# A change to a kernel

A Trainium2 kernel in raw Bass. Each change is traced through the code before it is run; then its result is given, and at the end why.

## The inputs

From the reference program:

~~~python
kernel_name = 'mk_recurrent_d1_jaxref_r4_c4e8fe'
_drawn_inputs = setup_inputs
def setup_inputs(seed: int=0):
    np.random.seed(seed)
    _w = jnp.asarray
    def _L0_attn_setup():
        import jax, jax.numpy as jnp
        import numpy as np
        B, N, E = (4, 1024, 512)
        H_DIM = 512
        HEADS = 16
        DH = H_DIM // HEADS
        LN_EPS = 1e-05
        def _heads(t):
            b, n, _ = t.shape
            return t.reshape(b, n, HEADS, DH).transpose(0, 2, 1, 3)
        def _layernorm(x, g, b):
            mu = jnp.mean(x, axis=-1, keepdims=True)
            var = jnp.mean(jnp.square(x - mu), axis=-1, keepdims=True)
            return (x - mu) * jax.lax.rsqrt(var + LN_EPS) * g + b
        key = jax.random.key(seed)
        ks = jax.random.split(key, 10)
        s = 1.0 / np.sqrt(E)
        so = 1.0 / np.sqrt(H_DIM)
        return {'x': jax.random.normal(ks[0], (B, N, E), jnp.float32), 'Wqk': jax.random.normal(ks[1], (E, H_DIM), jnp.float32) * s, 'bqk': jnp.zeros((H_DIM,), jnp.float32), 'Wv': jax.random.normal(ks[2], (E, H_DIM), jnp.float32) * s, 'bv': jnp.zeros((H_DIM,), jnp.float32), 'Wu': jax.random.normal(ks[3], (E, H_DIM), jnp.float32) * s, 'bu': jnp.zeros((H_DIM,), jnp.float32), 'Wo': jax.random.normal(ks[4], (H_DIM, E), jnp.float32) * so, 'bo': jnp.zeros((E,), jnp.float32), 'ln_g': jnp.ones((H_DIM,), jnp.float32), 'ln_b': jnp.zeros((H_DIM,), jnp.float32)}
    _L0_attn_in = _L0_attn_setup()
    def _L0_ffn_setup():
        import jax, jax.numpy as jnp
        import numpy as np
        DIM_IN = 512
        DIM_HIDDEN = 2048
        key = jax.random.key(seed)
        k_x, k_g, k_u, k_d = jax.random.split(key, 4)
        s_in = 1.0 / np.sqrt(DIM_IN)
        s_hid = 1.0 / np.sqrt(DIM_HIDDEN)
        x = jax.random.normal(k_x, (4, 512, DIM_IN), dtype=jnp.float32)
        w_gate = jax.random.uniform(k_g, (DIM_HIDDEN, DIM_IN), jnp.float32, -s_in, s_in)
        w_up = jax.random.uniform(k_u, (DIM_HIDDEN, DIM_IN), jnp.float32, -s_in, s_in)
        w_down = jax.random.uniform(k_d, (DIM_IN, DIM_HIDDEN), jnp.float32, -s_hid, s_hid)
        return {'x': x, 'w_gate': w_gate, 'w_up': w_up, 'w_down': w_down}
    _L0_ffn_in = _L0_ffn_setup()
    _d = {'L0_attn_x': _L0_attn_in['x'], 'L0_attn_Wqk': _L0_attn_in['Wqk'], 'L0_attn_bqk': _L0_attn_in['bqk'], 'L0_attn_Wv': _L0_attn_in['Wv'], 'L0_attn_bv': _L0_attn_in['bv'], 'L0_attn_Wu': _L0_attn_in['Wu'], 'L0_attn_bu': _L0_attn_in['bu'], 'L0_attn_Wo': _L0_attn_in['Wo'], 'L0_attn_bo': _L0_attn_in['bo'], 'L0_attn_ln_g': _L0_attn_in['ln_g'], 'L0_attn_ln_b': _L0_attn_in['ln_b'], 'L0_ffn_w_gate': _L0_ffn_in['w_gate'], 'L0_ffn_w_up': _L0_ffn_in['w_up'], 'L0_ffn_w_down': _L0_ffn_in['w_down']}
    _x0 = _d['L0_attn_x']
    _d['L0_attn_x'] = jax.random.normal(jax.random.fold_in(jax.random.key(seed), 1), (1, 2048, 512), dtype=_x0.dtype)
    del _x0
    return _d
def setup_inputs(seed=0):
    import zlib
    import numpy as np
    out = dict(_drawn_inputs(seed))
    spreads = {'L0_attn_bqk': (0.0, 0.458),
     'L0_attn_bv': (0.0, 0.569),
     'L0_attn_bu': (0.0, 0.8),
     'L0_attn_bo': (0.0, 0.8),
     'L0_attn_ln_g': (1.0, 0.6),
     'L0_attn_ln_b': (0.0, 0.8)}
    factors = {}
    for name, (base, spread) in spreads.items():
        noise = np.random.default_rng([zlib.crc32(name.encode()), seed]).standard_normal(out[name].shape)
        drawn = base * np.exp(spread * noise) if base else spread * noise
        out[name] = jnp.asarray(drawn.astype(out[name].dtype))
    for name, factor in factors.items():
        out[name] = (out[name] * factor).astype(out[name].dtype)
    return out
~~~

## The kernel

This version passes the check below. Parts that the changes do not touch are left out, as marked.

~~~python
from contextlib import ExitStack
import numpy as np
import concourse.bass as bass
from concourse import mybir
from concourse.alu_op_type import AluOpType as ALU
ACT = mybir.ActivationFunctionType
F32 = mybir.dt.float32
F32R = mybir.dt.float32r
P = 128
TILE = 512
EPS = 1e-5
WARM_UP = (10, 1, 6)
DH = 32
A11, A12, A22, S1, S2, S3, S4 = range(7)
T2, T3, T1, T4 = range(4)
N_PROD = 7
BLOCK_11, BLOCK_12, BLOCK_21, BLOCK_22 = range(4)
def build(nc, x, xT, w_in, w_down, w_v, w_o, bqk, bu, bo, ln_g, ln_b, bv, outT):
    N, D = x.shape
    NT = N // TILE
    NB = TILE // P
    NK = D // P
    NCP = w_down.shape[0]
    NG = w_in.shape[0]
    OP = 2 * P
    SLOT = N_PROD * OP
    assert D == TILE and NT == 4 and NB == 4 and NK == 4 and NG == 2 * NCP + 4
    K0, U0, GATE0 = 0, 2, 4
    LAST = 2 * NG - 1
    ctx = ExitStack()
    with ctx:
        def sb(name, shape, dt=F32):
            return ctx.enter_context(nc.sbuf_tensor(name, shape, dt))
        def sem(name):
            return ctx.enter_context(nc.semaphore(name))
        def scratch(name, shape):
            return nc.dram_tensor(name, shape, F32).ap()
        q_dram = scratch("q_dram", (NT, P, NK, TILE))
        turn_dram = scratch("turn_dram", (2 * NT, P // DH, P, TILE))
        u_dram = scratch("u_dram", (NT, P, NK, TILE))
        y_dram = scratch("y_dram", (NT, P, NK, TILE))
        g_dram = scratch("g_dram", (2, P, NK, TILE))
        rows_dram = scratch("rows_dram", (2, 2, TILE))
        ops_dram = scratch("ops_dram", (NG, 2, P, SLOT))
        wd_dram = scratch("wd_dram", (2, P, 2 * TILE))
        seven_dram = scratch("seven_dram", (NCP - 1, P, 2, N_PROD, OP))
        xb_hi = [sb(f"xb{j}_hi", [P, NK, TILE], F32R) for j in range(2)]
        xb_lo = [sb(f"xb{j}_lo", [P, NK, TILE], F32R) for j in range(2)]
        xt_hi = sb("xt_hi", [P, 8, TILE], F32R)
        xt_lo = sb("xt_lo", [P, 8, TILE], F32R)
        wop_hi = sb("wop_hi", [P, 2 * SLOT], F32R)
        wop_lo = sb("wop_lo", [P, 2 * SLOT], F32R)
        wd = sb("wd", [P, 4 * TILE], F32R)
        t4 = sb("t4", [P, 2, TILE], F32R)
        h_hi = sb("h_hi", [P, 4, TILE], F32R)
        h_lo = sb("h_lo", [P, 4, TILE], F32R)
        raw = sb("raw", [P, 4, TILE])
        raw_down = sb("raw_down", [P, 2, TILE])
        wsum = sb("wsum", [P, 4, OP])
        u2 = sb("u2", [P, TILE])
        u3 = sb("u3", [P, TILE])
        g = sb("g", [P, 4, TILE])
        hb = sb("hb", [P, 4, TILE])
        f = sb("f", [P, 8, TILE])
        ra = sb("ra", [P, 8, TILE])
        rb = sb("rb", [P, 8, TILE])
        kvblk = sb("kvblk", [P, NK, P])
        cols = sb("cols", [P, 5, NK])
        ident = sb("ident", [P, P])
        stats = sb("stats", [P, 2, NB, 6])
        moments = sb("moments", [P, 2, NB, 2])
        shift = sb("shift", [P, 2, NB])
        veps = sb("veps", [P, 2, NB])
        rstd = sb("rstd", [P, 2, NB])
        half = sb("half", [P, NB])
        BQK, BU, BO, LNG, LNB = range(5)
        banks = ctx.enter_context(nc.psum_tensor("bank", [P, 8, TILE], F32))
        bank = [banks[:, b, :] for b in range(8)]
        BA, BB, BC, BD = range(4)
        consts_loaded = sem("consts_loaded")
        bv_loaded = sem("bv_loaded")
        x_loaded = [[sem(f"x{j}_loaded{b}") for b in range(NB)] for j in range(2)]
        w_loaded = [sem(f"w_loaded{j}") for j in range(2)]
        d_loaded = sem("d_loaded")
        q_loaded = sem("q_loaded")
        u_loaded = sem("u_loaded")
        y_loaded = [sem(f"y_loaded{t}") for t in range(3)]
        g_loaded = [sem(f"g_loaded{t}") for t in range(2)]
        xt_loaded = [sem(f"xt_loaded{t}") for t in range(NT)]
        xt_ready = [sem(f"xt_ready{j}") for j in range(2)]
        rows_stored = sem("rows_stored")
        rows_loaded = sem("rows_loaded")
        wo_loaded = sem("wo_loaded")
        ops_stored = [sem(f"ops_stored{j}") for j in range(2)]
        wd_stored = sem("wd_stored")
        ds_stored = sem("ds_stored")
        ops_loaded = [[sem(f"ops_loaded{j}_{n}") for n in range(4)] for j in range(2)]
        wd_loaded = sem("wd_loaded")
        wd_rest_loaded = sem("wd_rest_loaded")
        q_stored = [sem(f"q_stored{j}") for j in range(2)]
        u_stored = [sem(f"u_stored{j}") for j in range(2)]
        g_stored = sem("g_stored")
        y_stored = sem("y_stored")
        out_stored = sem("out_stored")
        ident_zeroed = sem("ident_zeroed")
        ident_ready = sem("ident_ready")
        ln_stats = sem("ln_stats")
        ln_moments = sem("ln_moments")
        ln_veps = sem("ln_veps")
        half_ready = sem("half_ready")
        ln_rstd = sem("ln_rstd")
        ln_shift = sem("ln_shift")
        x_normal = sem("x_normal")
        z_normal = sem("z_normal")
        tr_ready = sem("tr_ready")
        x_copied = sem("x_copied")
        x_applied = sem("x_applied")
        wv_split_dve = sem("wv_split_dve")
        x_hi = sem("x_hi")
        x_split = sem("x_split")
        t_sum_dve = sem("t_sum_dve")
        t_sum_pool = sem("t_sum_pool")
        t_hi = sem("t_hi")
        t_split = sem("t_split")
        v_ready = sem("v_ready")
        v_biased = sem("v_biased")
        v_done = sem("v_done")
        s_sum = sem("s_sum")
        w_hi = sem("w_hi")
        w_split = sem("w_split")
        d_hi = sem("d_hi")
        d_split = sem("d_split")
        ds_sum = sem("ds_sum")
        ds_hi = sem("ds_hi")
        ds_split = sem("ds_split")
        ht_sum = sem("ht_sum")
        ht_sum_dve = sem("ht_sum_dve")
        ht_hi = sem("ht_hi")
        ht_split = sem("ht_split")
        ht_split_dve = sem("ht_split_dve")
        f_final = sem("f_final")
        prod_done = sem("prod_done")
        p1_done = sem("p1_done")
        u2_done = sem("u2_done")
        u3_done = sem("u3_done")
        c11_done = sem("c11_done")
        c22_done = sem("c22_done")
        c21_done = sem("c21_done")
        c12_done = sem("c12_done")
        k_shut = sem("k_shut")
        k_exp = sem("k_exp")
        k_done = sem("k_done")
        k_turned = sem("k_turned")
        k_turn_stored = sem("k_turn_stored")
        k_turn_loaded = [sem(f"k_turn_loaded{t}") for t in range(NT)]
        kv_ready = sem("kv_ready")
        kv_added = sem("kv_added")
        u_done = sem("u_done")
        gate_done = sem("gate_done")
        h_done = sem("h_done")
        h_rounded = sem("h_rounded")
        h_split = sem("h_split")
        f_ready = sem("f_ready")
        f_added = sem("f_added")
        g_done = sem("g_done")
        o_ready = sem("o_ready")
        zt_ready = sem("zt_ready")
        zg_done = sem("zg_done")
        y_done = sem("y_done")
        y_hi = sem("y_hi")
        y_split = sem("y_split")
        y_split_pool = sem("y_split_pool")
        wo_hi = sem("wo_hi")
        wo_split = sem("wo_split")
        s_ready = sem("s_ready")
        s_taken = sem("s_taken")
        out_done_pool = sem("out_done_pool")
        out_done_dve = sem("out_done_dve")
        block = ctx.enter_context(nc.Block())
        def f32(ap):
            return ap.bitcast(F32)
        def nat(i):
            return half_of(f if i < 2 else rb, i % 2)
        def v_home(t):
            return half_of(f if t < 2 else ra, t % 2)
        def knat_home(t):
            return half_of(ra if t < 2 else f, t % 2)
        def bv_home(p):
            return (hb[:, 0, :], u3[:, :])[p]
        def x_row(i, n):
            return nat(i)[:, n, :]
        def half_of(region, j):
            return region[:, 4 * j:4 * j + 4, :]
        def two(region, o):
            return region[:, 2 * o:2 * o + 2, :]
        def ring(gamma):
            return gamma + 1 + gamma // NG
        def v_ring(p):
            return (NG + 1) * p
        def parts(r, n):
            return 4 * r + n + (r > 0) + (r > NG + 1)
        def splits(r, n):
            return parts(r, n) - (r > 0)
        def raw_loads(r):
            return r // 2 + 1 + (r % 2 == 1 or r > NG + 1)
        def wop(tensor, gamma, op, n=1):
            place = (0, 1, 6, 2, 3, 4, 5)[op] if ring(gamma) % 2 == 0 else (1, 2, 0, 3, 4, 5, 6)[op]
            at = (ring(gamma) % 2) * SLOT + place * OP
            return tensor[:, at:at + n * OP]
        def wv_of(tensor, p, k, columns=slice(0, TILE)):
            at = k * TILE if p == 0 else 2 * SLOT - (k + 1) * TILE
            return tensor[:, at + columns.start:at + columns.stop]
        V_PIECES = [[(0, slice(0, TILE)), (1, slice(0, TILE)), (2, slice(0, TILE)), (3, own), (3, spill)]
                    for own, spill in ((slice(0, OP), slice(OP, TILE)), (slice(OP, TILE), slice(0, OP)))]
        def raw_slot(r):
            return raw[:, 2 * (r % 2):2 * (r % 2) + 2, :]
        def raw_of(gamma):
            return raw_slot(ring(gamma))
        def raw_v(p, k):
            return raw_slot(v_ring(p) + k // 2)[:, k % 2, :]
        PART_OPS = ((A11, 2, 0), (S1, 2, 2), (S3, 2, 4), (A22, 1, 6))
        def part_of(tensor, gamma, n):
            op, ops, _ = PART_OPS[n]
            return wop(tensor, gamma, op, ops)
        def part_in_dram(j, lo, n):
            _, ops, at = PART_OPS[n]
            return ops_dram[j][lo][:, at * OP:(at + ops) * OP]
        def by_seven(C):
            return NCP <= C < 2 * NCP - 1
        def sevens(C):
            return min(max(C - NCP, 0), NCP - 1)
        def sums(C, n):
            return 8 * C + 6 * sevens(C) + n
        def h_parts(C, n):
            return 4 * C - sevens(C) + n
        def drained(C, i):
            return sums(C, (12, 11, 13, 14)[i] if by_seven(C) else NK + i + 1)
        def wd_plain(lo, u):
            return wd[:, (2 * lo + u) * TILE:(2 * lo + u + 1) * TILE]
        def wd_block(lo, op):
            return wd_sevens()[:, lo, op, :]
        def wd_sevens():
            return wd[:, 0:2 * N_PROD * P].rearrange("p (l a n) -> p l a n", l=2, a=N_PROD)
        def ds_stage(tensors):
            return tensors[1][:, 0:2, :].rearrange("p a n -> p (a n)")
        def h_operand(lo, op):
            return {"B11": (h_hi, h_lo)[lo][:, BLOCK_11, :], "B21": (h_hi, h_lo)[lo][:, BLOCK_21, :],
                    "B22": (h_hi, h_lo)[lo][:, BLOCK_22, :], T1: (h_hi, h_lo)[lo][:, BLOCK_12, :],
                    T3: (xb_hi, xb_lo)[lo][1][:, 0, :], T2: (xb_hi, xb_lo)[lo][1][:, 1, :],
                    T4: t4[:, lo, :]}[op]
        def h_sum(op):
            return hb[:, {T1: BLOCK_11, T3: BLOCK_12, T2: BLOCK_22, T4: BLOCK_21}[op], :]
        H_SUMS = (T1, T3, T2, T4)
        def op_of(xb, xt, o):
            return (xb[0][:, 0:2, :], two(xt, T2), two(xt, T3), two(xt, T1), xb[0][:, 2:4, :], two(xt, T4),
                    xb[1][:, 2:4, :])[o]
        def y_part(xb, xt, t):
            return (xt[:, 0:4, :], xb[0], xb[1], xt[:, 4:8, :])[t]
        def wo_of(tensor, k):
            return tensor[:, k * TILE:(k + 1) * TILE]
        def y_fp32(t):
            return (None, half_of(raw, 0), half_of(ra, 0), half_of(ra, 1))[t]
        def y_block(t, m):
            if t > 0:
                return y_fp32(t)[:, m, :]
            return raw_down[:, m, :] if m < 2 else wsum[:, 2 * m - 4:2 * m - 2, :].rearrange("p a n -> p (a n)")
        def gate_of(t):
            return (half_of(g, 0), half_of(rb, 0), half_of(f, 0), half_of(f, 1))[t]
        def residual(t):
            return (half_of(hb, 0), half_of(rb, 1), half_of(g, 0), half_of(raw, 0))[t]
        def group(p, j):
            return NG * p + j
        def gate(p, c):
            return NG * p + GATE0 + 2 * c
        def up(p, c):
            return gate(p, c) + 1
        def kv_bank(t):
            return 4 + t % 2
        def s_bank(t, m):
            return (4 if t == 2 else 0) + m
        def copied(i, b):
            return NB * i + b + 1
        def tokens_of(two_blocks):
            return two_blocks.rearrange("p k (b n) -> p k b n", b=NB)
        def transposed_x1(o):
            return banks[:, 0:NB, 2 * o * P:2 * (o + 1) * P].rearrange("p b (k n) -> p k b n", k=2)
        def prods(gamma, n=N_PROD):
            return N_PROD * gamma + n
        @block.sync
        def _(sp):
            def load_half_wv(r, n):
                sp.dma_start(raw_slot(r + n), w_v[:, 2 * n:2 * n + 2, :]).then_inc(w_loaded[(r + n) % 2], 16)
            def load_x(i, blocks=range(NB)):
                for b in blocks:
                    sp.dma_start(nat(i)[:, b, :], x[i * TILE + b * P:i * TILE + (b + 1) * P, :])\
                      .then_inc(x_loaded[i % 2][b], 16)
            def load_x_spread(i):
                spread = x[i * TILE:(i + 1) * TILE, :].rearrange("(p b) d -> p b d", b=NB)
                for b in range(NB):
                    sp.dma_start(nat(i)[:, b, :], spread[:, b, :]).then_inc(x_loaded[i % 2][b], 16)
            def load_wv_again():
                r = v_ring(1)
                for n in range(2):
                    sp.wait_ge(w_split, splits(r - 2 + n, 4))
                    load_half_wv(r, n)
            def store_ops(gamma):
                for n in range(4):
                    sp.wait_ge(w_split, splits(ring(gamma), n + 1))
                    for lo, tensor in enumerate((wop_hi, wop_lo)):
                        sp.dma_start(part_in_dram(gamma, lo, n), f32(part_of(tensor, gamma, n)))\
                          .then_inc(ops_stored[gamma % 2], 16)
            def load_ops(gamma, which=(1, 0, 3, 2)):
                if gamma > LAST:
                    return
                j = gamma % NG
                for n in which:
                    if j == K0 + 1 or j == K0 and n == 3:
                        sp.wait_ge(v_ready, 2 * NB * 2)
                    else:
                        sp.wait_ge(prod_done, prods(gamma - (1 if j == K0 else 2), (5, 4, 7, 6)[n]))
                    if j <= K0 + 1:
                        sp.wait_ge(ops_stored[(NG - 1 - j) % 2], 16 * 8 * (NG // 2))
                    for lo, tensor in enumerate((wop_hi, wop_lo)):
                        sp.dma_start(f32(part_of(tensor, gamma, n)), part_in_dram(j, lo, n))\
                          .then_inc(ops_loaded[j % 2][n], 16)
            def store_wd(c):
                sp.wait_ge(d_split, 2 * (c + 1))
                for lo in range(2):
                    if c == NCP - 1:
                        sp.dma_start(wd_dram[lo], f32(wd[:, 2 * lo * TILE:2 * (lo + 1) * TILE])).then_inc(wd_stored, 16)
                        continue
                    sp.dma_start(seven_dram[c][:, lo, A11, :], f32(wd_plain(lo, 0)[:, 0:OP])).then_inc(wd_stored, 16)
                    sp.dma_start(seven_dram[c][:, lo, A12:A22 + 1, :].rearrange("p a n -> p (a n)"),
                                 f32(wd_plain(lo, 1))).then_inc(wd_stored, 16)
            def store_ds(c):
                sp.wait_ge(ds_split, 2 * (c + 1))
                for lo, tensors in enumerate((xb_hi, xb_lo)):
                    sp.dma_start(seven_dram[c][:, lo, S1:S4 + 1, :].rearrange("p a n -> p (a n)"), f32(ds_stage(tensors)))\
                      .then_inc(ds_stored, 16)
            def load_sevens(c, g_, first, last, loaded):
                columns = slice(g_ * P, (g_ + 1) * P)
                if first == A11 and last == S4:
                    sp.dma_start(f32(wd[:, 0:2 * N_PROD * P]).rearrange("p (a n) -> p a n", n=P),
                                 seven_dram[c].rearrange("p l a n -> p (l a) n")[:, :, columns]).then_inc(loaded, 16)
                    return
                for lo in range(2):
                    sp.dma_start(f32(wd_sevens()[:, lo, first:last + 1, :]), seven_dram[c][:, lo, first:last + 1, columns])\
                      .then_inc(loaded, 16)
            def load_wd(c):
                sp.wait_ge(f_ready, sums(NCP + c, 0))
                if c == NCP - 1:
                    for lo in range(2):
                        sp.dma_start(f32(wd[:, 2 * lo * TILE:2 * (lo + 1) * TILE]), wd_dram[lo]).then_inc(wd_loaded, 16)
                    return
                if c == 0:
                    sp.wait_ge(wd_stored, 64 * (NCP - 1) + 32)
                    sp.wait_ge(ds_stored, 32 * (NCP - 1))
                load_sevens(c, 0, A11, S4, wd_loaded)
            def load_wd_second(c):
                sp.wait_ge(f_ready, sums(NCP + c, 4))
                load_sevens(c, 1, A11, A11, wd_loaded)
                load_sevens(c, 1, S1, S3, wd_loaded)
                sp.wait_ge(f_ready, sums(NCP + c, N_PROD))
                load_sevens(c, 1, A12, A22, wd_rest_loaded)
                load_sevens(c, 1, S4, S4, wd_rest_loaded)
            def load_raw(gamma):
                r = ring(gamma)
                sp.wait_ge(w_split, splits(r, 0) if gamma == 0 else splits(r - 2, 4))
                if gamma == K0 + 1:
                    sp.wait_ge(wv_split_dve, 1)
                sp.dma_start(raw_of(gamma), w_in[gamma % NG]).then_inc(w_loaded[r % 2], 16)
            def load_down(c):
                if c >= 1:
                    sp.wait_ge(d_split, 2 * c)
                    sp.wait_ge(ds_split, 2 * c)
                sp.dma_start(raw_down[:, :, :], w_down[c]).then_inc(d_loaded, 16)
            def store_q(p):
                sp.wait_ge(k_done, 8 * (p + 1))
                for j in range(2):
                    sp.dma_start(q_dram[2 * p + j], half_of(rb, j)).then_inc(q_stored[j], 16)
            def store_u(p, g_):
                sp.wait_ge(u_done, 6 * p + 3 * (g_ + 1))
                sp.wait_ge(c11_done, group(p, U0 + g_) + 1)
                for j in range(2):
                    sp.dma_start(u_dram[2 * p + j][:, 2 * g_:2 * g_ + 2, :], (hb, g)[g_][:, j::2, :])\
                      .then_inc(u_stored[g_], 16)
            def turn_store(n, region, stored):
                sp.dma_start(turn_dram[n].rearrange("g p x -> p g x"), region).then_inc(stored, 16)
            def turn_load(n, region, loaded):
                for g_ in range(P // DH):
                    own = slice(g_ * DH, (g_ + 1) * DH)
                    sp.dma_start(region[own, :, :], turn_dram[n][g_].rearrange("(g p) x -> p g x", p=DH)).then_inc(loaded, 16)
            def turn_store_k(t):
                sp.wait_ge(k_turned, NK * (t + 1))
                turn_store(t, knat_home(t), k_turn_stored)
            def turn_load_k(t):
                sp.wait_ge(k_turn_stored, 16 * (t + 1))
                turn_load(t, knat_home(t), k_turn_loaded[t])
            def store_rows(i):
                sp.wait_ge(ln_shift, NB * i)
                for n, rows in enumerate((rstd, shift)):
                    sp.dma_start(rows_dram[i % 2][n].rearrange("(p b) -> p b", b=NB), rows[:, i % 2, :]).then_inc(rows_stored, 16)
            def load_rows(i):
                sp.wait_ge(rows_stored, 32 * (i - 1))
                for n in range(2):
                    sp.dma_start(x_row(i, n), rows_dram[i % 2][n].partition_broadcast(P)).then_inc(rows_loaded, 16)
            def load_bv(p):
                sp.dma_start(bv_home(p), bv.partition_broadcast(P)).then_inc(bv_loaded, 16)
            load_x(0, range(0, 2))
            load_half_wv(0, 0)
            load_half_wv(0, 1)
            load_x(0, range(2, NB))
            load_x(1, range(0, 2))
            load_bv(0)
            load_x(1, range(2, NB))
            for dst, src in ((cols[:, BQK, :], bqk), (cols[:, BU, :], bu),
                             (cols[:, BO, :], bo), (cols[:, LNG, :], ln_g), (cols[:, LNB, :], ln_b)):
                sp.dma_start(dst, src).then_inc(consts_loaded, 16)
            load_raw(group(0, K0))
            load_raw(group(0, K0 + 1))
            load_down(0)
            def next_weights(gamma):
                if gamma < NG:
                    load_raw(gamma)
                    store_ops(gamma - 2)
                else:
                    load_ops(gamma)
            for p in range(2):
                next_weights(group(p, U0))
                if p == 1:
                    sp.wait_ge(g_done, 8)
                    for j in range(2):
                        sp.dma_start(g_dram[j], half_of(f, j)).then_inc(g_stored, 16)
                next_weights(group(p, U0 + 1))
                next_weights(gate(p, 0))
                store_q(p)
                store_u(p, 0)
                turn_store_k(2 * p)
                next_weights(up(p, 0))
                store_u(p, 1)
                if p == 0:
                    next_weights(gate(0, 1))
                turn_load_k(2 * p)
                turn_store_k(2 * p + 1)
                for c in range(NCP):
                    if p == 0 and c >= 1:
                        if c in (3, 5):
                            store_rows(c // 2 + 1)
                        store_ds(c - 1)
                        load_down(c)
                        if c in (3, 5):
                            load_rows(c // 2 + 1)
                    if p == 0 and c < NCP - 1:
                        next_weights(up(0, c + 1))
                        if c == 0:
                            turn_load_k(1)
                        if c < NCP - 2:
                            next_weights(gate(0, c + 2))
                        else:
                            store_ops(gate(0, c + 1))
                        store_wd(c)
                    elif p == 0:
                        load_wv_again()
                        store_ops(up(0, c))
                        load_ops(group(1, K0), (1, 0))
                        sp.wait_ge(c22_done, up(0, c) + 1)
                        load_bv(1)
                        load_ops(group(1, K0), (3, 2))
                        load_ops(group(1, K0 + 1))
                        store_wd(c)
                        load_wd(0)
                    elif c < NCP - 1:
                        next_weights(gate(1, c + 1))
                        if c == 0:
                            turn_load_k(NT - 1)
                    if p == 1 and c >= 1:
                        load_wd_second(c - 1)
                        load_wd(c)
                    if p == 0 and c == 1:
                        sp.wait_ge(kv_added, 1 + 2)
                        for j in range(2):
                            sp.wait_ge(q_stored[j], 16)
                        load_x_spread(2)
                        load_x_spread(3)
                        for j in range(2):
                            sp.dma_start(half_of(ra, j), xT[:, :, (2 + j) * TILE:(3 + j) * TILE]).then_inc(xt_ready[j], 16)
                    s = c // 2
                    if p == 1 and c % 2 == 0 and 2 <= c <= 6:
                        sp.wait_ge(o_ready, NB * s)
                        sp.dma_start(half_of(ra, 0), q_dram[s]).then_inc(q_loaded, 16)
                    if p == 1 and c == 4:
                        sp.wait_ge(w_split, splits(v_ring(1), 5))
                        sp.dma_start(raw[:, :, :], w_o).then_inc(wo_loaded, 16)
                    if p == 1 and c == 1:
                        sp.wait_ge(kv_added, 1 + NT)
                        sp.dma_start(half_of(ra, 1), u_dram[0]).then_inc(u_loaded, 16)
                    if p == 1 and c % 2 == 1 and c >= 3:
                        sp.wait_ge(y_stored, 16 * s)
                        sp.dma_start(half_of(ra, 1), u_dram[s]).then_inc(u_loaded, 16)
                    if p == 1 and c == 3:
                        sp.dma_start(raw_down[:, :, :], y_dram[0][:, 0:2, :]).then_inc(y_loaded[0], 16)
                        sp.dma_start(wsum[:, :, :].rearrange("p a n -> p (a n)"),
                                     y_dram[0][:, 2:4, :].rearrange("p a n -> p (a n)")).then_inc(y_loaded[0], 16)
                    if p == 1 and c < NCP - 1:
                        load_ops(up(p, c + 1))
                    if p == 1 and c == 0:
                        sp.wait_ge(kv_added, NT)
                        for j in range(2):
                            sp.wait_ge(q_stored[j], 32)
                            sp.wait_ge(u_stored[j], 64)
                        sp.dma_start(half_of(ra, 0), q_dram[0]).then_inc(q_loaded, 16)
                    if p == 1 and c % 2 == 0 and 2 <= c <= 6:
                        sp.wait_ge(y_done, NK * s)
                        sp.dma_start(y_dram[s - 1], half_of(ra, 1)).then_inc(y_stored, 16)
            sp.wait_ge(h_done, 3 * 2 * NCP)
            sp.wait_ge(c11_done, LAST + 1)
            sp.wait_ge(g_stored, 32)
            sp.dma_start(gate_of(0), g_dram[0]).then_inc(g_loaded[0], 16)
            sp.wait_ge(y_split, NK)
            sp.dma_start(y_fp32(2), y_dram[2]).then_inc(y_loaded[2], 16)
            sp.wait_ge(wo_split, NK)
            sp.dma_start(y_fp32(1), y_dram[1]).then_inc(y_loaded[1], 16)
            sp.wait_ge(h_split, h_parts(2 * NCP - 1, 4))
            sp.dma_start(residual(0), xT[:, :, 0:TILE]).then_inc(xt_loaded[0], 16)
            def store_out(t, m, done, n):
                sp.wait_ge(done, n)
                sp.dma_start(outT[:, m, t * TILE:(t + 1) * TILE], residual(t)[:, m, :]).then_inc(out_stored, 16)
            for m in range(NK):
                store_out(0, m, out_done_pool, m + 1)
            sp.wait_ge(zt_ready, NK * NT)
            sp.dma_start(gate_of(1), g_dram[1]).then_inc(g_loaded[1], 16)
            sp.wait_ge(y_done, NK * NT)
            sp.dma_start(residual(1), xT[:, :, TILE:2 * TILE]).then_inc(xt_loaded[1], 16)
            sp.wait_ge(out_done_pool, NK)
            sp.dma_start(residual(2), xT[:, :, 2 * TILE:3 * TILE]).then_inc(xt_loaded[2], 16)
            sp.wait_ge(y_split_pool, NK)
            sp.dma_start(residual(3), xT[:, :, 3 * TILE:4 * TILE]).then_inc(xt_loaded[3], 16)
            for t in range(1, NT - 1):
                for m in range(NK):
                    store_out(t, m, out_done_pool, NK * t + m + 1)
            for m in range(NK):
                store_out(NT - 1, m, out_done_dve, m + 1)
            sp.wait_ge(out_stored, 16 * NK * NT)
        @block.gpsimd
        def _(pool):
            def power(n, blocks=slice(0, NB)):
                pool.wait_ge(ln_veps, NB * n + blocks.stop)
                pool.tensor_tensor(rstd[:, n % 2, blocks], veps[:, n % 2, blocks], half[:, blocks], ALU.pow)\
                    .then_inc(ln_rstd, blocks.stop - blocks.start)
            def weight_sums(gamma):
                c0, c1 = raw_of(gamma)[:, 0, :], raw_of(gamma)[:, 1, :]
                pool.wait_ge(w_loaded[ring(gamma) % 2], 16 * raw_loads(ring(gamma)))
                if gamma >= 1:
                    pool.wait_ge(w_split, splits(ring(gamma - 1), 3))
                    pool.wait_ge(ds_split, 2 * min(max((gamma - gate(0, 0) - 1) // 2, 0), NCP - 1))
                pool.tensor_tensor(wsum[:, 0, :], c1[:, 0:OP], c1[:, OP:2 * OP], ALU.add).then_inc(s_sum, 1)
                pool.tensor_tensor(wsum[:, 2, :], c0[:, 0:OP], c1[:, 0:OP], ALU.subtract).then_inc(s_sum, 1)
                pool.wait_ge(s_sum, 4 * gamma + 1)
                pool.tensor_tensor(wsum[:, 1, :], wsum[:, 0, :], c0[:, 0:OP], ALU.subtract).then_inc(s_sum, 1)
                pool.wait_ge(s_sum, 4 * gamma + 3)
                pool.tensor_tensor(wsum[:, 3, :], c0[:, OP:2 * OP], wsum[:, 1, :], ALU.subtract).then_inc(s_sum, 1)
            def weight_los(gamma, which=range(4)):
                c0, c1 = raw_of(gamma)[:, 0, :], raw_of(gamma)[:, 1, :]
                operands = ((c0, A11, 2), (wsum[:, 0:2, :].rearrange("p a n -> p (a n)"), S1, 2),
                            (wsum[:, 2:4, :].rearrange("p a n -> p (a n)"), S3, 2), (c1[:, OP:2 * OP], A22, 1))
                for n in which:
                    src, op, ops = operands[n]
                    pool.wait_ge(w_hi, parts(ring(gamma), n + 1))
                    pool.tensor_tensor(wop(wop_lo, gamma, op, ops), src, f32(wop(wop_hi, gamma, op, ops)), ALU.subtract)\
                        .then_inc(w_split, 1)
            def weights(gamma):
                weight_sums(gamma)
                weight_los(gamma)
            def wv_los(p, which=range(5)):
                for n in which:
                    k, part = V_PIECES[p][n]
                    pool.wait_ge(w_hi, parts(v_ring(p), n + 1))
                    pool.tensor_tensor(wv_of(wop_lo, p, k, part), raw_v(p, k)[:, part], f32(wv_of(wop_hi, p, k, part)),
                                       ALU.subtract).then_inc(w_split, 1)
            def down_los(C):
                for u in range(2):
                    pool.wait_ge(d_hi, 2 * C + u + 1)
                    pool.tensor_tensor(wd_plain(1, u), raw_down[:, u, :], f32(wd_plain(0, u)), ALU.subtract)\
                        .then_inc(d_split, 1)
            def down_sums(c):
                a11, a21 = raw_down[:, 0, 0:OP], raw_down[:, 0, OP:2 * OP]
                a12, a22 = raw_down[:, 1, 0:OP], raw_down[:, 1, OP:2 * OP]
                pool.wait_ge(d_loaded, 16 * (c + 1))
                pool.wait_ge(w_split, splits(ring(gate(0, c + 1)), 3))
                pool.tensor_tensor(wsum[:, 0, :], a21, a22, ALU.add).then_inc(ds_sum, 1)
                pool.tensor_tensor(wsum[:, 2, :], a11, a21, ALU.subtract).then_inc(ds_sum, 1)
                pool.wait_ge(ds_sum, 4 * c + 1)
                pool.tensor_tensor(wsum[:, 1, :], wsum[:, 0, :], a11, ALU.subtract).then_inc(ds_sum, 1)
                pool.wait_ge(ds_sum, 4 * c + 3)
                pool.tensor_tensor(wsum[:, 3, :], wsum[:, 1, :], a12, ALU.subtract).then_inc(ds_sum, 1)
            def down_sum_los(c):
                for n in range(2):
                    pool.wait_ge(ds_hi, 2 * c + n + 1)
                    half_ = slice(n * TILE, (n + 1) * TILE)
                    pool.tensor_tensor(ds_stage(xb_lo)[:, half_], wsum[:, 2 * n:2 * n + 2, :].rearrange("p a n -> p (a n)"),
                                       f32(ds_stage(xb_hi)[:, half_]), ALU.subtract).then_inc(ds_split, 1)
            def h_sums(C):
                c = C - NCP
                b12, b21, b22 = (hb[:, i, :] for i in (BLOCK_12, BLOCK_21, BLOCK_22))
                pool.wait_ge(h_done, 3 * C + 3)
                pool.wait_ge(ht_sum_dve, c + 1)
                pool.tensor_tensor(h_sum(T3), b22, b12, ALU.subtract).then_inc(ht_sum, 1)
                pool.wait_ge(h_split, h_parts(C, 1))
                pool.wait_ge(ht_sum, 3 * c + 1)
                pool.tensor_tensor(h_sum(T2), b22, h_sum(T1), ALU.subtract).then_inc(ht_sum, 1)
                h_sum_los(C, range(1, 3))
                pool.wait_ge(h_split, h_parts(C, 3))
                pool.wait_ge(ht_sum, 3 * c + 2)
                pool.tensor_tensor(h_sum(T4), h_sum(T2), b21, ALU.subtract).then_inc(ht_sum, 1)
                h_sum_los(C, range(3, 4))
            def h_sum_los(C, which):
                for n in which:
                    op = H_SUMS[n]
                    pool.wait_ge(ht_hi, 4 * (C - NCP) + n + 1)
                    pool.tensor_tensor(h_operand(1, op), h_sum(op), f32(h_operand(0, op)), ALU.subtract).then_inc(ht_split, 1)
            def token_sum_fourth():
                b21 = two(ra, 1)
                pool.wait_ge(t_sum_dve, 6)
                pool.tensor_tensor(two(rb, T4), b21, two(rb, T2), ALU.subtract).then_inc(t_sum_pool, 1)
            def token_sum_third():
                b12, b22 = two(ra, 2), two(ra, 3)
                pool.wait_ge(x_applied, 4 * NK)
                pool.tensor_tensor(two(rb, T3), b22, b12, ALU.subtract).then_inc(t_sum_pool, 1)
            pool.memset(half[:, :], -0.5).then_inc(half_ready, 1)
            pool.memset(ident[:, :], 0.0).then_inc(ident_zeroed, 1)
            pool.wait_ge(ident_zeroed, 1)
            pool.affine_select(out=ident[:, :], in_=ident[:, :], compare_op=ALU.not_equal, fill=1.0,
                               base=0, pattern=[[-1, P]], channel_multiplier=1).then_inc(ident_ready, 1)
            pool.wait_ge(half_ready, 1)
            power(0, slice(0, 1))
            power(0, slice(1, 2))
            wv_los(0, (0,))
            power(0, slice(2, 3))
            wv_los(0, (2,))
            power(0, slice(3, 4))
# ... lines 641 to 690 left out
        def _(act):
# ... lines 692 to 696 left out
                def free(n):
                    if gamma in (K0, K0 + 1):
                        act.wait_ge(v_ready, 2 * NB)
                    else:
                        act.wait_ge(prod_done, prods(gamma - 2, n))
                        act.wait_ge(ops_stored[gamma % 2], 16 * 8 * (gamma // 2))
# ... lines 703 to 743 left out
            def down_sum_his(c):
                act.wait_ge(ds_stored, 32 * c)
                for n in range(2):
                    act.wait_ge(ds_sum, 4 * c + 3 + n)
                    act.activation(ds_stage(xb_hi)[:, n * TILE:(n + 1) * TILE],
                                   wsum[:, 2 * n:2 * n + 2, :].rearrange("p a n -> p (a n)"), ACT.Copy).then_inc(ds_hi, 1)
# ... lines 750 to 758 left out
            def x_normals(i, blocks=range(NB)):
                act.wait_ge(ln_shift, NB * (i - 1) + blocks.stop)
                for b in blocks:
                    act.activation(nat(i)[:, b, :], nat(i)[:, b, :], ACT.Identity, bias=shift[:, i % 2, b:b + 1],
                                   scale=rstd[:, i % 2, b:b + 1]).then_inc(x_normal, 1)
# ... lines 764 to 771 left out
            def snapshot(gamma):
                act.wait_ge(prod_done, prods(gamma, 1))
                if gamma >= 1:
                    act.wait_ge(c12_done, gamma)
                act.activation(u2[:, :], bank[BA][:, :], ACT.Copy).then_inc(p1_done, 1)
            def x_his(i, b):
                tokens = slice(b * P, (b + 1) * P)
                act.wait_ge(tr_ready, NB * i + b + 1)
                act.activation(xb_hi[i][:, :, tokens], bank[b][:, :].rearrange("p (k n) -> p k n", k=NK), ACT.Copy)\
                   .then_inc(x_hi, 1)
# ... lines 782 to 807 left out
            def v_silus(i, blocks):
                for b in blocks:
                    act.wait_ge(v_biased, NB * i + b + 1)
                    act.activation(v_home(i)[:, b, :], v_home(i)[:, b, :], ACT.Silu).then_inc(v_done, 1)
# ... lines 812 to 856 left out
                def in_place(i, done):
                    act.wait_ge(done, gamma + 1)
                    act.activation(home[:, i, :], home[:, i, :], ACT.Silu,
                                   bias=cols[:, BU, 2 * j + i // 2:2 * j + i // 2 + 1]).then_inc(u_done, 1)
# ... lines 861 to 871 left out
                def in_place(i, done):
                    act.wait_ge(done, gamma + 1)
                    act.activation(g[:, i, :], g[:, i, :], ACT.Silu).then_inc(gate_done, 1)
# ... lines 875 to 884 left out
                def rounded(i, done, n):
                    act.wait_ge(done, n)
                    act.activation(h_hi[:, i, :], hb[:, i, :], ACT.Copy).then_inc(h_rounded, 1)
# ... lines 888 to 894 left out
            def f_silus(p):
                for n in range(8):
                    act.wait_ge(f_added, sums(NCP * (p + 1) - 1, n + 1))
                    act.activation(f[:, n, :], f[:, n, :], ACT.Silu).then_inc(g_done, 1)
            def zgs(s):
                if s >= 1:
                    act.wait_ge(y_done, NK * s)
                for m in range(NK):
                    act.wait_ge(zt_ready, NK * s + m + 1)
                    act.activation(half_of(rb, 1)[:, m, :], bank[4 + m][:, :], ACT.Identity,
                                   bias=cols[:, LNB, m:m + 1], scale=cols[:, LNG, m:m + 1]).then_inc(zg_done, 1)
            def wo_his(ks):
                act.wait_ge(wo_loaded, 16)
                for k in ks:
                    act.wait_ge(prod_done, prods(gate(1, NCP - 1)) if k < NK - 1 else prods(LAST, 6))
                    act.activation(wo_of(wop_hi, k), raw[:, k, :], ACT.Copy).then_inc(wo_hi, 1)
# ... lines 911 to 918 left out
            for p in range(2):
# ... lines 920 to 949 left out
                for c in range(1, NCP):
                    C = NCP * p + c
# ... lines 952 to 986 left out
        def _(dve):
            def ln_block(n, b, source):
                dve.bn_stats(stats[:, n % 2, b, :], source).then_inc(ln_stats, 1)
            def ln_moments_of(n, b):
                dve.wait_ge(ln_stats, NB * n + b + 1)
                dve.bn_aggr(moments[:, n % 2, b, :], stats[:, n % 2, b, :]).then_inc(ln_moments, 1)
            def ln_veps_of(n, blocks):
                dve.wait_ge(ln_moments, NB * n + blocks.stop)
                dve.tensor_scalar(veps[:, n % 2, blocks], moments[:, n % 2, blocks, 1], EPS, None, ALU.add)\
                   .then_inc(ln_veps, blocks.stop - blocks.start)
# ... lines 997 to 1003 left out
            def z_apply(n, source, dst, blocks):
                dve.wait_ge(ln_rstd, NB * (n + 1))
                for b in blocks:
                    dve.tensor_scalar(dst[:, b, :], source(b), moments[:, n % 2, b, 0:1], rstd[:, n % 2, b:b + 1],
                                      ALU.subtract, ALU.mult).then_inc(z_normal, 1)
            def x_shift(n, blocks):
                dve.wait_ge(ln_rstd, NB * n + blocks.stop)
                dve.scalar_tensor_tensor(out=shift[:, n % 2, blocks], in0=moments[:, n % 2, blocks, 0], scalar=-1.0,
                                         in1=rstd[:, n % 2, blocks], op0=ALU.mult, op1=ALU.mult)\
                   .then_inc(ln_shift, blocks.stop - blocks.start)
            def x_scale_of(i):
                dve.wait_ge(x_normal, NB * (i - 1))
                ln_scale_of(i, lambda b: nat(i)[:, b, :],
                            lambda b: dve.wait_ge(x_loaded[i % 2][b], 16 * (i // 2 + 1)))
            def x_moments(i, b):
                dve.wait_ge(x_loaded[i][b], 16)
                ln_block(i, b, nat(i)[:, b, :])
                ln_moments_of(i, b)
                ln_veps_of(i, slice(b, b + 1))
# ... lines 1023 to 1033 left out
            def x_normal_block(b):
                dve.wait_ge(ln_rstd, b + 1)
                dve.tensor_scalar(nat(0)[:, b, :], nat(0)[:, b, :], moments[:, 0, b, 0:1], rstd[:, 0, b:b + 1],
                                  ALU.subtract, ALU.mult).then_inc(x_normal, 1)
            def x_los(i, blocks):
                for b in blocks:
                    dve.wait_ge(x_hi, NB * i + b + 1)
                    tokens = slice(b * P, (b + 1) * P)
                    dve.tensor_tensor(xb_lo[i][:, :, tokens], bank[b][:, :].rearrange("p (k n) -> p k n", k=NK),
                                      f32(xb_hi[i][:, :, tokens]), ALU.subtract).then_inc(x_split, 1)
            def x_op_los(n):
                j, o = ((1, 0), (0, 0), (0, 1), (1, 1))[n]
                dve.wait_ge(x_hi, 2 * NB + n + 1)
                dve.tensor_tensor(xb_lo[j][:, 2 * o:2 * o + 2, :], two(ra, 2 * j + o), f32(xb_hi[j][:, 2 * o:2 * o + 2, :]),
                                  ALU.subtract).then_inc(x_split, 1)
# ... lines 1049 to 1065 left out
            def t_los(p, which=range(4)):
                for n in which:
                    op = (T2, T3, T1, T4)[n]
                    dve.wait_ge(t_hi, (2, 3, 1, 4)[n] if p == 0 else 4 * p + n + 1)
                    dve.tensor_tensor(two(xt_lo, op), two(rb, op), f32(two(xt_hi, op)), ALU.subtract).then_inc(t_split, 1)
            def wv_lo_second():
                k, part = V_PIECES[0][1]
                dve.wait_ge(w_hi, parts(0, 2))
                dve.tensor_tensor(wv_of(wop_lo, 0, k, part), raw_v(0, k)[:, part], f32(wv_of(wop_hi, 0, k, part)),
                                  ALU.subtract).then_inc(wv_split_dve, 1)
            def v_biases(i, blocks):
                for b in blocks:
                    dve.wait_ge(v_ready, NB * i + b + 1)
                    dve.tensor_tensor(v_home(i)[:, b, :], bank[4 + b][:, :], bv_home(i // 2), ALU.add).then_inc(v_biased, 1)
# ... lines 1080 to 1122 left out
            def c22(gamma, dst, bias=None):
                dve.wait_ge(u3_done, gamma + 1)
                dve.wait_ge(prod_done, prods(gamma, 4))
                block_sum(dst, BC, u3, bias).then_inc(c22_done, 1)
            def c21(gamma, dst, bias=None):
                dve.wait_ge(prod_done, prods(gamma, 6))
                block_sum(dst, BD, u2, bias).then_inc(c21_done, 1)
            def c12(gamma, dst, bias=None):
                dve.wait_ge(prod_done, prods(gamma, 7))
                block_sum(dst, BC, u2, bias).then_inc(c12_done, 1)
            def block_sum(dst, psum, u, bias):
                if bias is None:
                    return dve.tensor_tensor(dst, bank[psum][:, :], u[:, :], ALU.add)
                return dve.scalar_tensor_tensor(out=dst, in0=bank[psum][:, :], scalar=bias, in1=u[:, :],
                                                op0=ALU.add, op1=ALU.add)
# ... lines 1138 to 1149 left out
            def k_elu(p, j, n):
                i = (BLOCK_22, BLOCK_11, BLOCK_21, BLOCK_12)[n]
                kq = half_of(rb, i % 2)[:, 2 * j + i // 2, :]
                dve.wait_ge(k_exp, 8 * p + 4 * j + n + 1)
                dve.scalar_tensor_tensor(out=kq, in0=g[:, i, :], scalar=-1.0, in1=kq, op0=ALU.add, op1=ALU.max)\
                   .then_inc(k_done, 1)
# ... lines 1156 to 1164 left out
            def k_turn(t, which):
# ... lines 1166 to 1168 left out
                for m in which:
                    dve.transpose(knat_home(t)[:, :, m * P:(m + 1) * P].rearrange("p g (b n) -> p g b n", b=NB),
                                  half_of(rb, t % 2)[:, m, :].rearrange("p (b g n) -> p g b n", b=NB, n=DH)).then_inc(k_turned, 1)
            def gate_blocks(gamma, meanwhile=None):
# ... lines 1173 to 1197 left out
            def h_lo_part(C, n, i):
                dve.wait_ge(h_rounded, h_parts(C, n))
                dve.tensor_tensor(h_lo[:, i, :], hb[:, i, :], f32(h_hi[:, i, :]), ALU.subtract).then_inc(h_split, 1)
# ... lines 1201 to 1222 left out
            def h_sum_lo_first(C):
                dve.wait_ge(ht_hi, 4 * (C - NCP) + 1)
                dve.tensor_tensor(h_operand(1, T1), h_sum(T1), f32(h_operand(0, T1)), ALU.subtract)\
                   .then_inc(ht_split_dve, 1)
# ... lines 1227 to 1267 left out
            def f_finish():
                dve.wait_ge(f_added, sums(2 * NCP - 1, 0))
                for g_ in range(2):
                    c12_, c21_, c22_ = (f[:, n, :] for n in (NK + g_, 2 + g_, NK + 2 + g_))
                    dve.tensor_tensor(c12_, c22_, c12_, ALU.subtract).then_inc(f_final, 1)
                    dve.tensor_tensor(c21_, c22_, c21_, ALU.subtract).then_inc(f_final, 1)
# ... lines 1274 to 1282 left out
            def o_block(b):
                return bank[4 + b][:, :]
# ... lines 1285 to 1291 left out
            def y_products(s):
                dve.wait_ge(u_loaded, 16 * (s + 1))
                for m in range(NK):
                    dve.wait_ge(zg_done, NK * s + m + 1)
                    dve.tensor_tensor(half_of(ra, 1)[:, m, :], half_of(ra, 1)[:, m, :], half_of(rb, 1)[:, m, :], ALU.mult)\
                       .then_inc(y_done, 1)
            def y_los(t, which=range(NK)):
                for m in which:
                    dve.wait_ge(y_hi, NK * t + m + 1)
                    dve.tensor_tensor(y_part(xb_lo, xt_lo, t)[:, m, :], y_block(t, m),
                                      f32(y_part(xb_hi, xt_hi, t)[:, m, :]), ALU.subtract).then_inc(y_split, 1)
# ... lines 1303 to 1311 left out
            for p in range(2):
# ... lines 1313 to 1339 left out
                for c in range(1, NCP):
                    C = NCP * p + c
# ... lines 1342 to 1398 left out
        def _(pe):
            def product(out, w, a, first, last, onto=False):
                pe.matmul(out, w[0], a[0], start=first, stop=False, skip_group_check=onto)
                pe.matmul(out, w[0], a[1], start=False, stop=False, skip_group_check=onto)
                return pe.matmul(out, w[1], a[0], start=False, stop=last, skip_group_check=onto)
            def keep_warm(products):
                for _ in range(products):
                    pe.matmul(bank[7][:, 0:P], ident[:, :], ident[:, :], start=True, stop=True)
# ... lines 1407 to 1436 left out
                def x_of(region, b, k):
                    return region[0][:, k, b * P:(b + 1) * P]
# ... lines 1439 to 1460 left out
            def operand_ready(gamma, n):
                if gamma % NG == K0:
                    pe.wait_ge(t_split, 4 * (gamma // NG) + (0, 1, 2, 3, 3, 4, 4)[n])
# ... lines 1464 to 1499 left out
            def accumulate_kv(t):
# ... lines 1501 to 1506 left out
                for m in range(NK):
                    for b in range(NB):
                        for j in range(P // DH):
                            head = slice(m * P + j * DH, m * P + (j + 1) * DH)
                            last = pe.matmul(bank[kv_bank(t)][j * DH:(j + 1) * DH, head], knat_home(t)[:, j, m * P + b * DH:m * P + (b + 1) * DH],
                                             v_home(t)[:, b, head], start=b == 0, stop=b == NB - 1)
                last.then_inc(kv_ready, 1)
# ... lines 1514 to 1629 left out
            for p in range(2):
# ... lines 1631 to 1641 left out
                for c in range(1, NCP):
                    C = NCP * p + c
# ... lines 1644 to 1648 left out
                    def rest_of_down():
                        project_down_by_seven(C - 1, 1)
                        if c % 2 == 1:
                            attend(c // 2, C - 1)
                        else:
                            transpose_z(c // 2 - 1, C - 1)
# ... lines 1655 to 1661 left out
def kernel(L0_attn_x, L0_attn_Wqk, L0_attn_bqk, L0_attn_Wv, L0_attn_bv, L0_attn_Wu, L0_attn_bu, L0_attn_Wo,
# ... lines 1663 to 1668 left out
    def by_group(v):
        return np.ascontiguousarray(np.asarray(v).reshape(nk, P).T)
    def rows(w):
        return np.ascontiguousarray(np.asarray(w).reshape(nk, P, -1).transpose(1, 0, 2))
    def column_groups(w):
        w = np.asarray(w)
        w = w.reshape(nk, P, w.shape[1] // (2 * P), 2, P)
        return w.transpose(2, 1, 3, 0, 4).reshape(w.shape[2], P, 2, nk * P)
# ... lines 1677 to 1691 left out
    args = {name: nc.dram_tensor(f"in_{name}", a.shape, mybir.dt.from_np(a.dtype), kind="ExternalInput").ap()
            for name, a in arrays.items()}
    outT = nc.dram_tensor("outT", (P, nk, n), F32, kind="ExternalOutput").ap()
# ... lines 1695 to 1699 left out
~~~

## The check

Each version is built for the chip and then run in the instruction-level simulator with its race detector on. The run must end, and the outputs must be finite and agree with the reference within bounds. A version can fail by a data race, a semaphore race, a deadlock, NaN or inf, wrong values, a read of memory that it has not written, or a refusal by the build. The simulator fills memory that was never written with NaN and refuses most reads of bytes that still belong to an earlier tile.

## Change 1, to the kernel above

~~~diff
--- before.py
+++ after.py
@@ -151,7 +151,7 @@
         k_exp = sem("k_exp")
         k_done = sem("k_done")
         k_turned = sem("k_turned")
-        k_turn_stored = sem("k_turn_stored")
+        k_turn_stored = [sem(f"k_turn_stored{t}") for t in range(NT)]
         k_turn_loaded = [sem(f"k_turn_loaded{t}") for t in range(NT)]
         kv_ready = sem("kv_ready")
         kv_added = sem("kv_added")
@@ -392,9 +392,9 @@
                     sp.dma_start(region[own, :, :], turn_dram[n][g_].rearrange("(g p) x -> p g x", p=DH)).then_inc(loaded, 16)
             def turn_store_k(t):
                 sp.wait_ge(k_turned, NK * (t + 1))
-                turn_store(t, knat_home(t), k_turn_stored)
+                turn_store(t, knat_home(t), k_turn_stored[t])
             def turn_load_k(t):
-                sp.wait_ge(k_turn_stored, 16 * (t + 1))
+                sp.wait_ge(k_turn_stored[t], 16)
                 turn_load(t, knat_home(t), k_turn_loaded[t])
             def store_rows(i):
                 sp.wait_ge(ln_shift, NB * i)
@@ -435,13 +435,13 @@
                 next_weights(gate(p, 0))
                 store_q(p)
                 store_u(p, 0)
-                turn_store_k(2 * p)
                 next_weights(up(p, 0))
                 store_u(p, 1)
+                turn_store_k(2 * p)
+                turn_store_k(2 * p + 1)
                 if p == 0:
                     next_weights(gate(0, 1))
-                turn_load_k(2 * p)
-                turn_store_k(2 * p + 1)
+                    turn_load_k(0)
                 for c in range(NCP):
                     if p == 0 and c >= 1:
                         if c in (3, 5):
@@ -472,6 +472,7 @@
                     elif c < NCP - 1:
                         next_weights(gate(1, c + 1))
                         if c == 0:
+                            turn_load_k(2)
                             turn_load_k(NT - 1)
                     if p == 1 and c >= 1:
                         load_wd_second(c - 1)
~~~

### Trace

1. Hunks in diff order.
   - `k_turn_stored` becomes four semaphores, one per t.
   - `turn_store_k(t)` increments `k_turn_stored[t]`; `turn_load_k(t)` waits for 16 on it.
   - On the sync queue, `turn_store_k(2 * p)` moves below `next_weights(up(p, 0))` and `store_u(p, 1)`, and `turn_store_k(2 * p + 1)` follows directly, above `next_weights(gate(0, 1))`. `turn_load_k(0)` stays before the c loop.
   - `turn_load_k(2)` moves into p=1, c=0, after `next_weights(gate(1, 1))`. Buffers: `ra` halves for t=0,1, `f` halves for t=2,3, and `turn_dram[0..3]`.

2. Are semaphore counts right? `turn_store` issues one DMA with increment 16. Each t is stored once, so each new semaphore goes 0 to 16 and its wait asks for 16. Two stores can now be in flight before the first load. With one shared counter, engine completions of store 1 could have helped meet 16; the Trainium skill warns of exactly this and asks for one semaphore per in-flight transfer. The split removes it. Printed uses of the old name are only these two functions. Three more semaphores on roughly 130 stay below the 256 on the core, of which some are reserved.

3. Can a load overwrite bytes before their store has read them? For t=0, `turn_load_k(0)` writes `ra[0:4]` and `turn_dram[0]` is read, both after `k_turn_stored[0]` reaches 16. For t=1 the home is `ra[4:8]`, t=2 `f[0:4]`, t=3 `f[4:8]`, each behind its own full count. The four loads of one t touch separate 32-partition groups and add to 64 on `k_turn_loaded[t]`, as before. The halves are disjoint, so a store of t=1 beside a load of t=0 shares nothing.

4. Can later traffic reach these homes sooner relative to the moved transfers? Loads of `xT` into `ra` wait `kv_added` 3 at p=0, c=1. The `q_dram[0]` load into `ra[0:4]` waits `kv_added` 4, and the `u_dram[0]` load waits 5. Those waits are intact. The g_dram stores from `f` are still issued earlier at p=1; the guard inside `k_turn` is left out but is not moved.

5. Does the hoisted wait for `k_turned` 8 close a cycle at p=0? Before it, the queue has issued raw loads for groups 0 to 5 and stored ops through group 3. Group 5 weights need `prod_done` of group 3 and `ops_stored[1]` at 16·8·2 = 256, supplied by groups 1 and 3. So groups 4 and 5 can both get weights without anything below the wait. Group 6 cannot: `load_raw(6)` and `store_ops(4)` are now below it.

6. Could `k_turn(1)` need group 6 weights? On ACT, `weight_his(6)` may stand in front of work for group 5, so a `k_turn(1)` placed late in group 5 could be caught: DVE behind ACT, ACT behind `load_raw(6)`, sync behind `k_turned`. The placement of `k_turn` calls is left out. Printed facts point to an earlier spot: at p=1 the old code already waits `k_turned` 16 before `load_ops(gate(1, 1))`, and `gate_blocks(gamma, meanwhile=None)` has a slot for interleaved work. K groups are 0 and 1, and `store_q` already requires `k_done` 8, so both transposes' inputs exist before group 5's load. No printed line shows a cycle; the p=1 comparison does not exclude one, because stored operands need no ACT work there.

7. Does the delayed `turn_load_k(2)` close a cycle at p=1? Before it, `load_ops(gate(1, 1))` waits for `prods(NG+4, 5)`, 4, 7, 6, so all of gate(1,0). If PE ran `accumulate_kv(2)` before finishing gate(1,0), PE would wait on `k_turn_loaded[2]` for ever. The call's place is left out. The old load already came after `prod_done` for group NG+3, `u_done` 12 and c11 of NG+3, so the accumulation was expected no earlier than gate(1,0). The consumer wait `kv_added` 4 stands after `load_ops(up(1, 1))`, which needs all products of up(1,0); that fits accumulation around or after group up(1,0). No printed dependency puts it inside gate(1,0).

8. Does t=0 have the same exposure? `turn_load_k(0)` now also follows store 1's wait. It still precedes c=0 and `load_raw(7)`. Its accumulation would have to precede `k_turn(1)` in a dependency of DVE to hang; banks 4 and 5 serve t=0 and 1, and no printed line makes `k_turn(1)` wait for `kv_ready`.

9. Values: each DMA moves the same bytes to the same places, so results do not change if the run ends. The riskiest change is the hoisted `k_turned` 8 wait above `load_raw(6)`, with the later load of t=2 second. Both could only hang through unseen placements; `load_raw(5)` and `store_ops(3)`, issued above the wait, let groups 4 and 5 receive weights. The per-t wait for 16 closes memory ordering. The forecast is a pass, with deadlock the remaining risk.

Verdict before the run: it passes the check (chance of passing: 68 in 100).

### Result

The version passed the check. It also gave the right result on a Trainium2 chip.

## Why change 1 passed

A near version failed with a semaphore race:

~~~text
SemaphoreRace: SP (I-160) waits for semaphore $199 k_turn_stored >= 16, which can be met by SP (I-142) (incremented it to 16) and also by SP (I-144) (incremented it to 32): on hardware the wait may pass after either.
~~~

From that version to this one:

~~~diff
--- before.py
+++ after.py
@@ -152,5 +152,5 @@
         k_done = sem("k_done")
         k_turned = sem("k_turned")
-        k_turn_stored = sem("k_turn_stored")
+        k_turn_stored = [sem(f"k_turn_stored{t}") for t in range(NT)]
         k_turn_loaded = [sem(f"k_turn_loaded{t}") for t in range(NT)]
         kv_ready = sem("kv_ready")
@@ -393,7 +393,7 @@
             def turn_store_k(t):
                 sp.wait_ge(k_turned, NK * (t + 1))
-                turn_store(t, knat_home(t), k_turn_stored)
+                turn_store(t, knat_home(t), k_turn_stored[t])
             def turn_load_k(t):
-                sp.wait_ge(k_turn_stored, 16 * (t + 1))
+                sp.wait_ge(k_turn_stored[t], 16)
                 turn_load(t, knat_home(t), k_turn_loaded[t])
             def store_rows(i):
~~~

The easiest break is at p=0. Now `turn_store_k(2 * p)` and `turn_store_k(2 * p + 1)` are issued back to back, before `turn_load_k(0)`, so both stores can be in flight when the load waits.

The near version differs only in keeping one counter with `sp.wait_ge(k_turn_stored, 16 * (t + 1))`. Its message names the case: a wait for 16 that I-142 can meet (to 16) and I-144 can also meet (to 32). These are likely the stores of t=0 and t=1.

The rule comes from the message and from the Trainium skill. A DMA's 16 comes from up to 16 engines finishing independently, so two transfers in flight on one semaphore can fill each other's count, and a wait that counts only one of them needs that one on its own semaphore, unless the other's increments are ordered after the wait or after the increments it counts.

`k_turn_stored = [sem(...)...]` with `sp.wait_ge(k_turn_stored[t], 16)` gives every wait one possible source. The load into `knat_home(t)` and the read of `turn_dram[t]` therefore follow the full store of t.

In the original kernel the order protected the single counter: `turn_load_k(2 * p)` waited before `turn_store_k(2 * p + 1)` was issued.

The moved waits close no cycle, as the passing run shows. The printed lines alone support this only in part, since the `k_turn` and `accumulate_kv` calls are left out.

The trace in hindsight. The forecast was right. Step 2 decided it: two stores in flight, separate counters, and the shared counter named as the danger, which the near run confirms.

The counts recompute: 256 on `ops_stored[1]` from groups 1 and 3, `k_turned` 8 and 16, `u_done` 12, and group NG+4 behind `load_ops(gate(1, 1))`.

Steps 6, 7 and 8 rested on left-out placements of `k_turn` and `accumulate_kv`; "that fits accumulation around or after group up(1,0)" is an inference. The pass settles their deadlock doubts for this program, and the chip's right result agrees, but neither shows where those calls stand.

To carry over. When a DMA store is moved ahead of the wait for an earlier store on the same semaphore, check whether that wait can be met by either; if it can, give each store its own semaphore or wait for both. Also check which weight loads fall behind each wait that moved up the queue.
